# A change to a kernel

A Trainium2 kernel in raw Bass. Each change is traced through the code before it is run; then its result is given, and at the end why.

## The inputs

From the reference program:

~~~python
kernel_name = 'mk_conv_attn_hybrid_d2_conv_nhwc128_e7f0a8'
~~~

The reference program's inputs, by name, type and shape:

~~~text
x: float32 [4, 64, 64, 128]
L0_conv_w_qkv: float32 [128, 384]
L0_conv_w_out: float32 [128, 128]
L0_conv_b_out: float32 [128]
L1_attn_W_qkv: float32 [384, 128]
L1_attn_W_out: float32 [128, 128]
L1_attn_b_out: float32 [128]
L1_attn_gn_w: float32 [128]
L1_attn_gn_b: float32 [128]
L1_ffn_router_w: float32 [128, 8]
L1_ffn_router_b: float32 [8]
L1_ffn_expert_w: float32 [8, 128, 128]
L1_ffn_expert_b: float32 [8, 128]
~~~

## The kernel

This version passes the check below. Parts that the changes do not touch are left out, as marked.

~~~python
import numpy as np
import concourse.bass as bass
from concourse import mybir
from contextlib import ExitStack
F32 = mybir.dt.float32
F32R = mybir.dt.float32r
U32 = mybir.dt.uint32
I32 = mybir.dt.int32
ALU = mybir.AluOpType
ACT = mybir.ActivationFunctionType
X_AX = mybir.AxisListType.X
P = 128
B = 4
N = 64 * 64
C = 128
T = N // P
H = 4
D = C // H
CH = 512
NCH = N // CH
TPB = CH // P
G = 32
EXPERTS = 8
SCALE0 = 10.0
SCALE1 = D ** -0.5
SAFE_BOUND = 40.0
MAGIC = 0x5F3759DF
STEPS = 2 * T
SCORED = STEPS * NCH
LEAD = 1
HEADS = (range(LEAD), range(LEAD, H))
PART = (slice(0, LEAD * CH), slice(LEAD * CH, H * CH))
RING = 6
HEAD = 12
LAG = 5
def aside(jt):
    return jt % 4 == 1
ASIDE = T // 4
ADDED = [jt for jt in range(T) if not aside(jt) and jt > 3]
ADDS = 2 * (2 + len(ADDED))
ADDS0 = 14
DADDS = ASIDE - 1
MERGE0 = 2
FREE0 = 2
NORMALISED = 8
GEN = STEPS * (NCH + 1)
def bank(tile, h):
    return 7 if h < LEAD else tile % 2 * 3 + h - LEAD
def freed_by(tile, p):
    return 2 * tile - 2 if p == 0 else 2 * tile - 3
def slot(jt):
    return (jt - (jt + 2) // 4) % RING
def valued_after(jt, first):
    if first:
        return [jt - LAG] if jt >= LAG else []
    if jt < LAG:
        return [jt - LAG]
    return [] if jt == LAG else [0] if jt == LAG + 1 else [1, 2] if jt == LAG + 2 else [jt - LAG]
def held_before(jt):
    return max(w for w in range(jt - 12, jt) if not aside(w % T) and slot(w % T) == slot(jt))
def adds_until(j):
    if j < 0:
        return adds_until(T + j) - ADDS
    return 2 if j in (0, 2) else 4 if j in (1, 3) else 2 * (3 + ADDED.index(j))
HALF = T // 2
HCH = NCH // 2
NDVE = EXPERTS // 2
EBUF = 3
PRE_LINKS = 31
MIX_LINKS = 141
def hybrid_kernel(nc, x, w_qkv0, w_out0, b_out0, w_qkvT, w_outT, b_out1, gn_w, gn_b, router_w, router_b,
# ... lines 72 to 75 left out
    with ctx:
        def sb(name, shape, dt=F32, stack=ctx):
            return stack.enter_context(nc.sbuf_tensor(name, shape, dt))
        def sem(name):
            return ctx.enter_context(nc.semaphore(name))
        def settle(engine):
            engine.sem_inc(s_settled, 1)
        X = sb("X", [P, T, C])
        XT = sb("XT", [P, N])
        Q = sb("Q", [P, N])
        K = sb("K", [P, N])
        V = sb("V", [P, T, C])
        KE = sb("KE", [P, 3 * N])
        EA = sb("EA", [P, 2, H * CH])
        RM = sb("RM", [P, H, CH])
        XN = sb("XN", [P, T, C])
        E = KE[:, :].rearrange("p (r n) -> p r n", r=RING)
        SQ = KE[:, 0:2 * N].rearrange("p (m n) -> p m n", m=2)
        KT, QE, Z = KE[:, 0:N], KE[:, N:2 * N], KE[:, 2 * N:3 * N]
        QT = EA[:, :, :].rearrange("p k n -> p (k n)")
        ACC = XT[:, :].rearrange("p (g n) -> p g n", g=2)
        DACC = RM[:, :, :].rearrange("p h n -> p (h n)")
        ZX = RM[:, :, :].rearrange("p (k t) n -> p k t n", k=2)
        WQKV = sb("WQKV", [P, 3 * C])
        WOUT0 = sb("WOUT0", [P, C])
        WR = sb("WR", [P, EXPERTS])
        RB = sb("RB", [P, EXPERTS])
        BO0 = sb("BO0", [P, C])
        BO1 = sb("BO1", [P, C])
        GNW = sb("GNW", [P, C])
        GNB = sb("GNB", [P, C])
        EB = sb("EB", [P, TPB, C])
        WEXP = sb("WEXP", [P, EXPERTS, C])
        WQKV1 = sb("WQKV1", [P, 3 * C])
        WOUT1 = sb("WOUT1", [P, C])
        CONST = sb("CONST", [P, 6 * P])
        IDENT = CONST[:, 0:P]
        GAVG = CONST[:, P:2 * P]
        ONES = CONST[:, 2 * P:3 * P]
        NEG = CONST[:, 3 * P:4 * P]
        BLOCK = CONST[:, 4 * P:5 * P]
        RANK = CONST[:, 5 * P:5 * P + EXPERTS]
        ST = sb("ST", [P, T, 6])
        MV = sb("MV", [P, 2])
        SMALL = sb("SMALL", [P, 16])
        KSUM = sb("KSUM", [P, 2])
        SS = sb("SS", [P, 2, NCH])
        MXS = sb("MXS", [P, NCH])
        RT = sb("RT", [P, T])
        RU = sb("RU", [P, T])
        RA = sb("RA", [P, T])
        RY = sb("RY", [P, T])
        MEAN = sb("MEAN", [P, T])
        FLAG = sb("FLAG", [P, 1], I32)
        NIL = sb("NIL", [P, 2, 2])
        PVC = sb("PVC", [P, CH])
        REC = sb("REC", [P, CH])
        SMC = sb("SMC", [P, CH])
        Z2 = sb("Z2", [P, 2, 2 * C])
        NM = sb("NM", [P, T])
        QM = sb("QM", [P, T * H])
        QSUM = sb("QSUM", [P, T * H])
        CTX = sb("CTX", [P, C])
        AT = sb("AT", [P, C])
        AT2 = sb("AT2", [P, C])
        GA = sb("GA", [P, C])
        GB = sb("GB", [P, C])
        L = sb("L", [P, T, EXPERTS])
        PR = sb("PR", [P, T, EXPERTS])
        OH = sb("OH", [P, T, EXPERTS])
        TK = sb("TK", [P, T, EXPERTS])
        GT = sb("GT", [P, T, EXPERTS])
        G32 = sb("G32", [P, T, 32])
        GTT = sb("GTT", [P, NCH, P])
        R1 = sb("R1", [P, 4, T])
        BK8 = ctx.enter_context(nc.psum_tensor("BK8", [P, 8, CH], F32))
        BK = [BK8[:, i, :] for i in range(8)]
        PV, SM = BK[6], BK[7]
# ... lines 154 to 197 left out
        s_mix = sem("s_mix")
        s_x0 = sem("s_x0")
        s_x1 = sem("s_x1")
        s_ln = sem("s_ln")
        s_z_d = sem("s_z_d")
# ... lines 203 to 223 left out
        s_y1 = sem("s_y1")
        s_y2 = sem("s_y2")
        s_bst = sem("s_bst")
        s_gst = sem("s_gst")
        s_route = sem("s_route")
        s_rt = sem("s_rt")
        s_rte = sem("s_rte")
# ... lines 231 to 239 left out
        COMB = T * NDVE
        PAIRS = T // 2 * 3
        def expert_bank(t, part):
            return BK[1 + 2 * (t % EBUF) + part]
        def exps(jt, p):
            return EA[:, jt // 4 % 2, PART[p]] if aside(jt) else E[:, slot(jt), PART[p]]
        def head_exps(jt, h):
            columns = slice(h * CH, (h + 1) * CH)
            return EA[:, jt // 4 % 2, columns] if aside(jt) else E[:, slot(jt), columns]
        def scored(tile, p):
            first = bank(tile, HEADS[p][0])
            return BK8[:, first:first + len(HEADS[p]), :]
        k_order = (*range(HCH, NCH), *range(HCH))
        q_order = (*range(1, NCH), 0)
# ... lines 254 to 267 left out
            def load_x(b):
                for i in range(4):
                    part = slice(i * T // 4 * C, (i + 1) * T // 4 * C)
                    sp.dma_start(XN[:, :, :].rearrange("p t c -> p (t c)")[:, part], x_v[b, :, part]).then_inc(s_x_in[i], 16)
            def store(b):
                for i in range(4):
                    part = slice(i * T // 4 * C, (i + 1) * T // 4 * C)
                    sp.wait_ge(s_zs, b * PAIRS + (i + 1) * PAIRS // 4)
                    sp.dma_start(out_v[b, :, part], X[:, :, :].rearrange("p t c -> p (t c)")[:, part]).then_inc(s_x_out[i], 16)
# ... lines 277 to 306 left out
                def normalise(c):
                    after = b * NCH + c + 1
                    pool.wait_ge(s_rec, after + 1)
                    pool.wait_ge(s_pvc, after + 1)
                    nc.gpsimd.tensor_tensor(Q[:, c * CH:(c + 1) * CH], PVC[:, :], REC[:, :], ALU.mult).then_inc(s_ot, 1)
                def maxima(c):
                    pool.wait_ge(s_gmax, b * GEN + c * STEPS + (STEPS + 1))
                    settle(pool)
                    rm = RM[:, :, :].rearrange("p h n -> p (h n)")
                    nc.gpsimd.partition_all_reduce(rm, rm, P, bass.bass_isa.ReduceOp.max).then_inc(s_gred, 1)
                def accumulate(c, k):
                    chunk = b * NCH + c
                    jt = 4 * k + 1
                    for p in range(2):
                        pool.wait_ge(s_exp, chunk * STEPS + (2 * jt + p + 1))
                        settle(pool)
                        if k == 1:
                            pool.wait_ge(s_adds, chunk * ADDS + (ADDS0 + adds_until(1)))
                            settle(pool)
                        nc.gpsimd.dma_start(DACC[:, PART[p]], EA[:, k % 2, PART[p]], accum_op=ALU.add).then_inc(s_dacc[p], 16)
                    freed(c, k)
                def freed(c, k):
                    for p in range(2):
                        pool.wait_ge(s_dacc[p], (b * NCH + c) * (16 * DADDS) + 16 * k)
                    settle(pool)
                    pool.sem_inc(s_free, 1)
                def added(c, k):
                    pool.wait_ge(s_gadd, (b * NCH + c) * (2 * ASIDE) + 2 * (k + 1))
                    settle(pool)
                    for p in range(2):
                        nc.gpsimd.dma_start(NIL[:, 0, p:p + 1], NIL[:, 1, p:p + 1], accum_op=ALU.add).then_inc(s_dacc[p], 16)
                    freed(c, k)
# ... lines 339 to 375 left out
        def _(act):
            act.sem_inc(s_pvc, 1)
            with act.Fori(0, batches) as b:
# ... lines 379 to 403 left out
                def copy_out(after):
                    act.wait_ge(s_pv, after * T + HEAD)
                    act.wait_ge(s_ot, after)
                    nc.scalar.activation(PVC[:, :], PV, ACT.Copy).then_inc(s_pvc, 1)
# ... lines 408 to 417 left out
                            before = jt - 8 if aside(jt) else held_before(jt)
                            act.wait_ge(s_pv, chunk * T + (HEAD + before + 1))
                            if aside(jt) and jt != 9:
                                act.wait_ge(s_free, chunk * DADDS + (FREE0 + jt // 4 - 2 + (jt < 8)))
                            else:
                                act.wait_ge(s_adds, chunk * ADDS + (ADDS0 + adds_until(before)))
                        act.wait_ge(s_scores, b * SCORED + c * STEPS + (s + 1))
                        nc.scalar.activation(exps(jt, p), scored(c * T + jt, p).rearrange("p a n -> p (a n)"), ACT.Exp,
                                             scale=SCALE0).then_inc(s_exp, 1)
                for c in range(NCH):
                    exponentials(c)
                copy_out(b * NCH + NCH)
                def transposed(done, c):
                    act.wait_ge(s_zT, b * (2 * NCH) + done * NCH + c + 1)
                    nc.scalar.activation(XT[:, c * CH:(c + 1) * CH], BK[c], ACT.Copy).then_inc(s_zc, 1)
                def normed(half):
                    act.wait_ge(s_ln, b * 2 + half + 1)
                    chunks = range(half * HCH, (half + 1) * HCH)
                    for c in chunks[1::2]:
                        for t in range(c * TPB, (c + 1) * TPB):
                            last = nc.scalar.activation(Z[:, t * C:(t + 1) * C], X[:, t, :], ACT.Identity,
                                                        bias=NM[:, t:t + 1], scale=RY[:, t:t + 1])
                        last.then_inc(s_z_a, 1)
                    for c in chunks:
                        transposed(0, c)
                def keys(c):
                    act.wait_ge(s_k1, b * NCH + c + 1)
                    nc.scalar.activation(K[:, c * CH:(c + 1) * CH], BK[c], ACT.Copy).then_inc(s_k1c, 1)
                def values1(c):
                    act.wait_ge(s_v1, b * NCH + c + 1)
                    nc.scalar.activation(V[:, c * TPB:(c + 1) * TPB, :].rearrange("p t c -> p (t c)"), BK[c],
                                         ACT.Copy).then_inc(s_v1c, 1)
                for half in range(2):
                    chunks = range(half * HCH, (half + 1) * HCH)
                    normed(half)
                    for c in chunks:
                        keys(c)
                    if half == 0:
                        for c in chunks:
                            values1(c)
                def q_exponentials(chunks):
                    for c in chunks:
                        act.wait_ge(s_q1s, b * NCH + c + 1)
                        nc.scalar.activation(QE[:, c * CH:(c + 1) * CH], QE[:, c * CH:(c + 1) * CH],
                                             ACT.Exp).then_inc(s_q1e, 1)
                q_exponentials(range(HCH // 2))
                act.wait_ge(s_k1x, b + 1)
                for half in (1, 0):
                    kh = K[:, half * HALF * P:(half + 1) * HALF * P]
                    nc.scalar.activation(kh, kh, ACT.Exp, bias=SMALL[:, 8:9],
                                         accum_out=KSUM[:, half:half + 1]).then_inc(s_k1e, 1)
                for c in range(HCH, NCH):
                    values1(c)
                q_exponentials(range(HCH // 2, HCH))
                for i, c in enumerate(k_order):
                    act.wait_ge(s_kT, b * NCH + i + 1)
                    nc.scalar.activation(KT[:, c * CH:(c + 1) * CH], BK[c], ACT.Copy).then_inc(s_kTc, 1)
                q_exponentials(range(HCH, NCH))
                for i, c in enumerate(q_order):
                    act.wait_ge(s_qT, b * NCH + i + 1)
                    nc.scalar.activation(QT[:, c * CH:(c + 1) * CH], BK[c], ACT.Copy).then_inc(s_qTc, 1)
                for c in range(NCH):
                    transposed(1, c)
                for half in range(2):
                    pr = PR[:, half * HALF:(half + 1) * HALF, :]
                    act.wait_ge(s_rt, b * 2 + half + 1)
                    nc.scalar.activation(pr, pr, ACT.Exp).then_inc(s_rte, 1)
                for t in range(T):
                    if t % HALF == 0:
                        act.wait_ge(s_gate, b * 2 + t // HALF + 1)
                    if t % 2 == 0 and t >= 4:
                        act.wait_ge(s_zs, b * PAIRS + 3 * (t // 2 - 2) + 1)
                    act.wait_ge(s_ex, b * T + t + 1)
                    for e in range(NDVE, EXPERTS):
                        k = slice((e - NDVE) * C, (e - NDVE + 1) * C)
                        last = nc.scalar.activation(ZX[:, t // 2 % 2, t % 2, k], expert_bank(t, 1)[:, k], ACT.Copy,
                                                    scale=GT[:, t, e:e + 1])
                    last.then_inc(s_zx, 1)
        @block.vector
        def _(dve):
            v = nc.vector
            def chain(done, before):
                n = [0]
                def link(instruction):
                    n[0] += 1
                    instruction.then_inc(done, 1)
                    dve.wait_ge(done, before + n[0])
                return link, n
            def rsqrt(link, y, a, n):
                t, u = RT[:, 0:n], RU[:, 0:n]
                link(v.tensor_scalar(t.bitcast(U32), a.bitcast(U32), 1, None, ALU.logical_shift_right))
                link(v.tensor_scalar(y.bitcast(I32), t.bitcast(I32), -1.0, float(MAGIC), ALU.mult, ALU.add))
                for _ in range(3):
                    link(v.tensor_tensor(u, y, y, ALU.mult))
                    link(v.scalar_tensor_tensor(u, u, -0.5, a, ALU.mult, ALU.mult))
                    link(v.scalar_tensor_tensor(y, u, 1.5, y, ALU.add, ALU.mult))
            def statistics(c):
                for t in range(c * TPB, (c + 1) * TPB):
                    last = v.bn_stats(ST[:, t, :], X[:, t, :])
                return last
            def deviations(mix_link, half, last):
                mix_link(last)
                tiles = slice(half * HALF, (half + 1) * HALF)
                me, qe, mo, qo = (ST[:, tiles, i] for i in (1, 2, 4, 5))
                ra, rt, ru = RA[:, 0:HALF], RT[:, 0:HALF], RU[:, 0:HALF]
                v.tensor_tensor(ru, qe, qo, ALU.add)
                mix_link(v.tensor_tensor(ra, me, mo, ALU.subtract))
                v.tensor_scalar(ru, ru, 1.0 / C, 1e-5, ALU.mult, ALU.add)
                mix_link(v.tensor_tensor(rt, ra, ra, ALU.mult))
                mix_link(v.scalar_tensor_tensor(ra, rt, 0.25, ru, ALU.mult, ALU.add))
                rsqrt(mix_link, RY[:, tiles], ra, HALF)
            def layernorm(mix_link, half, last):
                mix_link(last)
                tiles = slice(half * HALF, (half + 1) * HALF)
                me, qe, mo, qo = (ST[:, tiles, i] for i in (1, 2, 4, 5))
                mean, ra, rt, ru = MEAN[:, tiles], RA[:, 0:HALF], RT[:, 0:HALF], RU[:, 0:HALF]
                v.tensor_tensor(mean, me, mo, ALU.add)
                v.tensor_tensor(ru, qe, qo, ALU.add)
                mix_link(v.tensor_tensor(ra, me, mo, ALU.subtract))
                v.tensor_scalar(mean, mean, 0.5, None, ALU.mult)
                v.tensor_scalar(ru, ru, 1.0 / C, 1e-5, ALU.mult, ALU.add)
                mix_link(v.tensor_tensor(rt, ra, ra, ALU.mult))
                mix_link(v.scalar_tensor_tensor(ra, rt, 0.25, ru, ALU.mult, ALU.add))
                rsqrt(mix_link, RY[:, tiles], ra, HALF)
                v.scalar_tensor_tensor(NM[:, tiles], mean, -1.0, RY[:, tiles], ALU.mult, ALU.mult).then_inc(s_ln, 1)
                for c in range(half * HCH, (half + 1) * HCH, 2):
                    for t in range(c * TPB, (c + 1) * TPB):
                        last = v.tensor_scalar(Z[:, t * C:(t + 1) * C], X[:, t, :], MEAN[:, t:t + 1], RY[:, t:t + 1],
                                               ALU.subtract, ALU.mult)
                    last.then_inc(s_z_d, 1)
            dve.sem_inc(s_adds, ADDS0)
            dve.sem_inc(s_merge, MERGE0)
            dve.sem_inc(s_rec, 1)
            dve.sem_inc(s_gmax, 1)
            dve.wait_ge(s_const, 12 * 16)
            dve.wait_ge(s_cmean, 1)
            for i in range(2):
                w = WEXP[:, i * NDVE:(i + 1) * NDVE, :].rearrange("p e c -> p (e c)")
                v.tensor_tensor(w, BK[i], w, ALU.add)
            v.tensor_tensor(WR[:, :], BK[2][:, 0:EXPERTS], WR[:, :], ALU.add).then_inc(s_centred, 1)
            with dve.Fori(0, batches) as b:
                pre_link, pre_n = chain(s_pre, b * PRE_LINKS)
                for c in (*range(1, NCH), 0):
                    if c:
                        dve.wait_ge(s_xT, b * NCH + c + 1)
                    else:
                        dve.wait_ge(s_raw0, b + 1)
                    last = v.bn_stats(ST[:, c, :], BK[c])
                pre_link(last)
                settle(dve)
                v.bn_aggr(MV[:, :], ST[:, 0:NCH, :].rearrange("p a s -> p (a s)")).then_inc(s_cst, 1)
                dve.wait_ge(s_gm, b * 3 + 1)
                pre_link(v.tensor_copy(SMALL[:, 0:1], BK[0][:, 0:1]))
                pre_link(v.tensor_tensor(SMALL[:, 1:2], MV[:, 0:1], SMALL[:, 0:1], ALU.subtract))
                v.scalar_tensor_tensor(SMALL[:, 2:3], SMALL[:, 1:2], SMALL[:, 1:2], MV[:, 1:2],
                                       ALU.mult, ALU.add).then_inc(s_cst, 1)
                dve.wait_ge(s_gm, b * 3 + 2)
                pre_link(v.tensor_scalar(RA[:, 0:1], BK[0][:, 1:2], 1e-5, None, ALU.add))
                rsqrt(pre_link, SMALL[:, 3:4], RA[:, 0:1], 1)
                v.scalar_tensor_tensor(SMALL[:, 4:5], SMALL[:, 0:1], -1.0, SMALL[:, 3:4],
                                       ALU.mult, ALU.mult).then_inc(s_gn, 1)
                for c in range(0, NCH, 2):
                    v.tensor_scalar(XT[:, c * CH:(c + 1) * CH], XT[:, 0:CH] if c == 0 else BK[c],
                                    SMALL[:, 0:1], SMALL[:, 3:4], ALU.subtract, ALU.mult).then_inc(s_xn_dve, 1)
                def q_maximum(c):
                    dve.wait_ge(s_sq, b * NCH + c + 1)
                    return v.reduce_max(MXS[:, c:c + 1], SQ[:, 1, c * CH:(c + 1) * CH], X_AX)
                for c in range(NCH):
                    dve.wait_ge(s_proj, b * (3 * NCH) + c + 1)
                    v.tensor_copy(K[:, c * CH:(c + 1) * CH], BK[c]).then_inc(s_copied, 1)
                for c in range(NCH):
                    if c % 2 == 0:
                        dve.wait_ge(s_proj, b * (3 * NCH) + NCH + c + 1)
                        v.tensor_copy(Q[:, c * CH:(c + 1) * CH], BK[c]).then_inc(s_copied, 1)
                    if c:
                        q_maximum(c - 1)
                pre_link(q_maximum(NCH - 1))
                v.reduce_max(RA[:, 2:3], MXS[:, :], X_AX)
                pre_link(v.reduce_sum(RA[:, 0:2], SS[:, :, :], X_AX))
                pre_link(v.tensor_scalar(RA[:, 0:3], RA[:, 0:3], 1e-24, None, ALU.max))
                rsqrt(pre_link, SMALL[:, 6:9], RA[:, 0:3], 3)
                v.tensor_tensor(SMALL[:, 9:10], SMALL[:, 6:7], SMALL[:, 7:8], ALU.mult)
                pre_link(v.tensor_tensor(SMALL[:, 10:11], SMALL[:, 7:8], SMALL[:, 8:9], ALU.mult))
                v.tensor_tensor(SMALL[:, 14:15], SMALL[:, 10:11], RA[:, 2:3], ALU.mult).then_inc(s_bound, 1)
                first, others = slice(0, CH), slice(CH, N)
                v.tensor_scalar(Q[:, first], Q[:, first], SMALL[:, 9:10], None, ALU.mult).then_inc(s_qs, 1)
                dve.wait_ge(s_gm, b * 3 + 3)
                pre_link(v.reduce_max(SMALL[0:1, 15:16], BK[7][0:1, 0:H], X_AX))
                v.tensor_scalar(FLAG[0:1, :], SMALL[0:1, 15:16], SCALE1 * safe_bound / SCALE0, None,
                                ALU.is_gt).then_inc(s_flag, 1)
                dve.wait_ge(s_qh, b * (NCH // 2) + NCH // 2)
                v.tensor_scalar(Q[:, others], Q[:, others], SMALL[:, 9:10], None, ALU.mult).then_inc(s_qs, 1)
                dve.wait_ge(s_flag, b + 1)
                dve.wait_ge(s_bias, b * 4 + 1)
                assert pre_n[0] == PRE_LINKS, pre_n
                def maxima(first):
                    for s in range(STEPS):
                        jt, p = s // 2, s % 2
                        dve.wait_ge(s_gscore, first + (s + 1))
                        rm = RM[:, HEADS[p][0]:HEADS[p][-1] + 1, :]
                        if jt == 0:
                            v.tensor_copy(rm, scored(0, p)).then_inc(s_gmax, 1)
                        else:
                            dve.wait_ge(s_gmax, first + s)
                            v.tensor_tensor(rm, scored(0, p), rm, ALU.max).then_inc(s_gmax, 1)
                def merge(chunk, par, safe):
                    if not safe:
                        dve.wait_ge(s_adds, chunk * ADDS + ADDS0)
                        dve.sem_inc(s_merge, 2)
                        return
                    dve.wait_ge(s_free, chunk * DADDS + FREE0)
                    for p in range(2):
                        acc = ACC[:, par, PART[p]]
                        dve.wait_ge(s_adds, chunk * ADDS + (ADDS0 + p - 1))
                        v.tensor_tensor(acc, acc, DACC[:, PART[p]], ALU.add).then_inc(s_merge, 1)
                def reciprocals(after, ready, row_sums):
                    dve.wait_ge(ready, after)
                    dve.wait_ge(s_ot, after)
                    v.reciprocal(REC[:, :], row_sums).then_inc(s_rec, 1)
                def attend(c, safe):
                    chunk, par = b * NCH + c, c % 2
                    def before(work):
                        if c:
                            work()
                    def direct(jt):
                        for p in range(2):
                            acc = ACC[:, par, PART[p]]
                            dve.wait_ge(s_exp, chunk * STEPS + 2 * jt + p + 1)
                            dve.wait_ge(s_adds, chunk * ADDS + (ADDS0 + adds_until(jt - 1) + p - 1))
                            v.tensor_tensor(acc, acc, exps(jt, p), ALU.add).then_inc(s_gadd, 1)
# ... lines 648 to 672 left out
                                dve.wait_ge(s_gadd, chunk * (2 * ASIDE) + 2 * (jt // 4) + p + 1)
                            dve.wait_ge(s_adds, chunk * ADDS + (ADDS0 + 2 * (2 + i) + p - 1))
                            v.tensor_tensor(acc, acc, exps(jt, p), ALU.add).then_inc(s_adds, 1)
                    if not safe and c + 1 < NCH:
                        maxima(b * GEN + c * STEPS + STEPS)
                settle(dve)
                general = dve.value_load(FLAG[0:1, 0:1], min_val=0, max_val=1)
                with dve.If(general):
                    maxima(b * GEN)
                    for c in range(NCH):
                        attend(c, False)
                    dve.sem_inc(s_gmax, STEPS)
                    dve.wait_ge(s_scores, b * SCORED + SCORED)
                    v.memset(DACC, 0.0).then_inc(s_zero, 1)
                with dve.Else():
                    dve.sem_inc(s_zero, 1)
                    dve.sem_inc(s_gmax, GEN)
                    dve.sem_inc(s_gadd, NCH * 2 * ASIDE)
                    for c in range(NCH):
                        attend(c, True)
                mix_link, mix_n = chain(s_mix, b * MIX_LINKS)
                dve.wait_ge(s_bias, b * 4 + 4)
                def onto_x(ready, done, c):
                    dve.wait_ge(ready, b * NCH + c + 1)
                    part = X[:, c * TPB:(c + 1) * TPB, :].rearrange("p t c -> p (t c)")
                    v.tensor_tensor(part, BK[c], part, ALU.add).then_inc(done, 1)
                def onto_x_and_normed(ready, done, half):
                    first = half * HCH
                    for c in range(first, first + HCH):
                        onto_x(ready, done, c)
                        if c == 1 and ready is s_y0:
                            dve.wait_ge(s_zero, b + 1)
                            merge(b * NCH + NCH, 1, True)
                        if c > first:
                            dve.wait_ge(done, b * NCH + c)
                            statistics(c - 1)
                    dve.wait_ge(done, b * NCH + first + HCH)
                    layernorm(mix_link, half, statistics(first + HCH - 1))
                onto_x_and_normed(s_y0, s_x0, 0)
                dve.sem_inc(s_smc, 1)
                reciprocals(b * NCH + NCH, s_sum, SM)
                onto_x_and_normed(s_y0, s_x0, 1)
                def k_maxima(chunks):
                    for c in chunks:
                        dve.wait_ge(s_k1c, b * NCH + c + 1)
                        v.reduce_max(MXS[:, c:c + 1], K[:, c * CH:(c + 1) * CH], X_AX).then_inc(s_k1m, 1)
                def q_shifted(chunks):
                    for c in chunks:
                        g = slice(c * TPB * H, (c + 1) * TPB * H)
                        dve.wait_ge(s_q1, b * NCH + c + 1)
                        q = BK[c].rearrange("p (g d) -> p g d", d=D)
                        e = QE[:, c * CH:(c + 1) * CH].rearrange("p (g d) -> p g d", d=D)
                        mix_link(v.reduce_max(QM[:, g], q, X_AX))
                        v.tensor_tensor(e, q, QM[:, g].unsqueeze(2).to_broadcast([P, TPB * H, D]),
                                        ALU.subtract).then_inc(s_q1s, 1)
                def q_summed(places):
                    for c in q_order[places]:
                        g = slice(c * TPB * H, (c + 1) * TPB * H)
                        dve.wait_ge(s_q1e, b * NCH + c + 1)
                        mix_link(v.reduce_sum(QSUM[:, g], QE[:, c * CH:(c + 1) * CH].rearrange("p (g d) -> p g d", d=D), X_AX))
                        v.reciprocal(QSUM[:, g], QSUM[:, g]).then_inc(s_q1r, 1)
                k_maxima(range(HCH))
                q_shifted(range(HCH // 2))
                k_maxima(range(HCH, NCH))
                dve.wait_ge(s_k1m, b * NCH + NCH)
                mix_link(v.reduce_max(SMALL[:, 10:11], MXS[:, :], X_AX))
                v.tensor_scalar(SMALL[:, 8:9], SMALL[:, 10:11], -1.0, None, ALU.mult).then_inc(s_k1x, 1)
                q_shifted(range(HCH // 2, HCH))
                q_summed(slice(0, HCH - 1))
                q_shifted(range(HCH, NCH))
                q_summed(slice(HCH - 1, HCH))
                dve.wait_ge(s_k1e, b * 2 + 2)
                mix_link(v.tensor_tensor(SMALL[:, 9:10], KSUM[:, 0:1], KSUM[:, 1:2], ALU.add))
                mix_link(v.reciprocal(SMALL[:, 11:12], SMALL[:, 9:10]))
                dve.wait_ge(s_ctx, b * 2 + 1)
                v.scalar_tensor_tensor(CTX[:, :], BK[0][:, 0:C], SMALL[:, 11:12], BLOCK,
                                       ALU.mult, ALU.mult).then_inc(s_at, 1)
                q_summed(slice(HCH, NCH))
                dve.wait_ge(s_ctx, b * 2 + 2)
                v.scalar_tensor_tensor(AT[:, :], BO1[:, :], 1.0 / H, BK[0][:, C:2 * C],
                                       ALU.mult, ALU.add).then_inc(s_at, 1)
                mix_link(v.memset(G32[:, :, :], 0.0))
                for i, c in enumerate(q_order):
                    dve.wait_ge(s_y1, b * NCH + i + 1)
                    last = v.bn_stats(ST[:, c, :], BK[c])
                mix_link(last)
                settle(dve)
                v.bn_aggr(MV[:, :], ST[:, 0:NCH, :].rearrange("p a s -> p (a s)")).then_inc(s_bst, 1)
                dve.wait_ge(s_gst, b * 2 + 1)
                mix_link(v.tensor_copy(SMALL[:, 0:1], BK[0][:, 0:1]))
                mix_link(v.tensor_tensor(SMALL[:, 1:2], MV[:, 0:1], SMALL[:, 0:1], ALU.add))
                v.scalar_tensor_tensor(SMALL[:, 2:3], SMALL[:, 1:2], SMALL[:, 1:2], MV[:, 1:2],
                                       ALU.mult, ALU.add).then_inc(s_bst, 1)
                dve.wait_ge(s_gst, b * 2 + 2)
                mix_link(v.tensor_scalar(RA[:, 0:1], BK[0][:, 1:2], -1.0, 1e-5, ALU.mult, ALU.add))
                rsqrt(mix_link, SMALL[:, 3:4], RA[:, 0:1], 1)
                mix_link(v.tensor_scalar(GA[:, :], GNW[:, :], SMALL[:, 3:4], None, ALU.mult))
                v.scalar_tensor_tensor(GB[:, :], GA[:, :], SMALL[:, 0:1], GNB[:, :], ALU.mult, ALU.add)
                mix_link(v.tensor_tensor(AT2[:, :], AT[:, :], GA[:, :], ALU.mult))
                v.scalar_tensor_tensor(AT2[:, :], GB[:, :], 1.0 / H, AT2[:, :], ALU.mult, ALU.add).then_inc(s_at, 1)
                for half in range(2):
                    chunks = range(half * HCH, (half + 1) * HCH)
                    for c in chunks:
                        onto_x(s_y2, s_x1, c)
                    for c in chunks:
                        dve.wait_ge(s_x1, b * NCH + c + 1)
                        last = statistics(c)
                    deviations(mix_link, half, last)
                def over(x2):
                    return x2.unsqueeze(2).to_broadcast([P, HALF, EXPERTS])
                def rows(x3, half):
                    return x3[:, half * HALF:(half + 1) * HALF]
                def logits(half):
                    l = rows(L, half)
                    bank = BK[7 * half][:, 0:HALF * EXPERTS].rearrange("p (t e) -> p t e", e=EXPERTS)
                    dve.wait_ge(s_route, b * 2 + half + 1)
                    mix_link(v.tensor_tensor(l, bank, over(rows(RY, half)), ALU.mult))
                    mix_link(v.tensor_tensor(l, l, RB[:, :].unsqueeze(1).to_broadcast([P, HALF, EXPERTS]), ALU.add))
                    mix_link(v.reduce_max(rows(R1[:, 0, :], half), l, X_AX))
                    v.tensor_tensor(rows(PR, half), l, over(rows(R1[:, 0, :], half)), ALU.subtract).then_inc(s_rt, 1)
                rank = RANK.unsqueeze(1).to_broadcast([P, HALF, EXPERTS])
                def probabilities(half):
                    pr, total = rows(PR, half), rows(R1[:, 1, :], half)
                    dve.wait_ge(s_rte, b * 2 + half + 1)
                    mix_link(v.reduce_sum(total, pr, X_AX))
                    mix_link(v.reciprocal(total, total))
                    mix_link(v.tensor_tensor(pr, pr, over(total), ALU.mult))
                def pick(half, best, onehot):
                    pr, top, best, onehot = (rows(x, half) for x in (PR, R1[:, 0, :], R1[:, best, :], onehot))
                    mix_link(v.reduce_max(best, pr, X_AX))
                    mix_link(v.tensor_tensor(onehot, pr, over(best), ALU.is_equal))
                    mix_link(v.tensor_tensor(onehot, onehot, rank, ALU.mult))
                    mix_link(v.reduce_max(top, onehot, X_AX))
                    mix_link(v.tensor_tensor(onehot, rank, over(top), ALU.is_equal))
                def second(half):
                    pr = rows(PR, half)
                    mix_link(v.scalar_tensor_tensor(pr, rows(OH, half), -2.0, pr, ALU.mult, ALU.add))
                    pick(half, 3, TK)
                def gates(half):
                    total, p1, p2 = (rows(R1[:, i, :], half) for i in (1, 2, 3))
                    oh, tk = rows(OH, half), rows(TK, half)
                    mix_link(v.tensor_tensor(total, p1, p2, ALU.add))
                    mix_link(v.reciprocal(total, total))
                    v.tensor_tensor(p1, p1, total, ALU.mult)
                    mix_link(v.tensor_tensor(p2, p2, total, ALU.mult))
                    v.tensor_tensor(oh, oh, over(p1), ALU.mult)
                    mix_link(v.tensor_tensor(tk, tk, over(p2), ALU.mult))
                    g = rows(G32, half)[:, :, 0:EXPERTS]
                    mix_link(v.tensor_tensor(g, oh, tk, ALU.add))
                    v.tensor_tensor(rows(GT, half), g, over(rows(RY, half)), ALU.mult).then_inc(s_gate, 1)
                def gates_out(half):
                    dve.wait_ge(s_gtT, b * 2 + half + 1)
                    v.tensor_copy(GTT[:, HCH * half:HCH * (half + 1), :].rearrange("p a n -> p (a n)"),
                                  BK[7 * half]).then_inc(s_gtc, 1)
                def combine(c):
                    part = X[:, c * TPB:(c + 1) * TPB, :].rearrange("p t c -> p (t c)")
                    dve.wait_ge(s_ebm, b * NCH + c + 1)
                    v.tensor_tensor(part, BK[7 * (c // HCH)], part, ALU.add).then_inc(s_eba, 1)
                    dve.wait_ge(s_eba, b * NCH + c + 1)
                    for t in range(c * TPB, (c + 1) * TPB):
                        dve.wait_ge(s_ex, b * T + t + 1)
                        for e in range(NDVE):
                            if e:
                                dve.wait_ge(s_comb, b * COMB + t * NDVE + e)
                            v.scalar_tensor_tensor(X[:, t, :], expert_bank(t, 0)[:, e * C:(e + 1) * C],
                                                   GT[:, t, e:e + 1], X[:, t, :], ALU.mult, ALU.add).then_inc(s_comb, 1)
                logits(0)
                probabilities(0)
                pick(0, 2, OH)
                second(0)
                gates(0)
                logits(1)
                gates_out(0)
                combine(0)
                probabilities(1)
                pick(1, 2, OH)
                combine(1)
                second(1)
                combine(2)
                gates(1)
                gates_out(1)
                combine(3)
                for c in range(HCH, NCH):
                    combine(c)
                assert mix_n[0] == MIX_LINKS, mix_n
        @block.tensor
        def _(pe):
            def mm(o, lhsT, rhs, start=True, stop=True, shared=False):
                return nc.tensor.matmul(o, lhsT, rhs, start=start, stop=stop, skip_group_check=shared)
            def transposes(dst, src, c):
                for t in range(c * TPB, (c + 1) * TPB):
                    last = nc.tensor.transpose(dst[:, (t % TPB) * P:(t % TPB + 1) * P], src(t), IDENT)
                return last
            pe.sem_inc(s_pv, HEAD)
            pe.wait_ge(s_const, 12 * 16)
            pe.wait_ge(s_eb, TPB * 16)
            for i in range(2):
                mm(BK[i], NEG, WEXP[:, i * NDVE:(i + 1) * NDVE, :].rearrange("p e c -> p (e c)"))
            mm(BK[2][:, 0:EXPERTS], NEG, WR[:, :]).then_inc(s_cmean, 1)
            pe.wait_ge(s_centred, 1)
            with pe.Fori(0, batches) as b:
                with pe.If(b):
                    pe.wait_ge(s_comb, b * COMB)
                    pe.wait_ge(s_zx, b * T)
                    settle(pe)
                for c in range(NCH):
                    if c % 2 == 0:
                        pe.wait_ge(s_x_in[c // 2], b * 16 + 16)
                    transposes(BK[c], lambda t: XN[:, t, :], c).then_inc(s_xT, 1)
                pe.wait_ge(s_raw0, b + 1)
                pe.wait_ge(s_cst, b * 2 + 1)
                mm(BK[0][:, 0:1], GAVG, MV[:, 0:1]).then_inc(s_gm, 1)
                pe.wait_ge(s_cst, b * 2 + 2)
                mm(BK[0][:, 1:2], GAVG, SMALL[:, 2:3]).then_inc(s_gm, 1)
                def projected(c, m):
                    mm(BK[c], WQKV[:, m * C:(m + 1) * C], XT[:, c * CH:(c + 1) * CH]).then_inc(s_proj, 1)
                for c in range(NCH):
                    if c % 2:
                        pe.wait_ge(s_xn_act, b * 4 + (c + 1) // 2)
                    else:
                        pe.wait_ge(s_xn_dve, b * 4 + c // 2 + 1)
                    projected(c, 1)
                for c in range(NCH):
                    pe.wait_ge(s_copied, b * (NCH + NCH // 2) + c + 1)
                    projected(c, 0)
                for c in range(NCH):
                    if c % 2:
                        pe.wait_ge(s_qh, b * (NCH // 2) + c // 2 + 1)
                    else:
                        pe.wait_ge(s_copied, b * (NCH + NCH // 2) + NCH + c // 2 + 1)
                    if c == NCH - 2:
                        pe.wait_ge(s_bound, b + 1)
                        pe.wait_ge(s_qh, b * (NCH // 2) + NCH // 2)
                        mm(BK[7][0:1, 0:H], SMALL[:, 14:15], BLOCK[:, 0:P:D]).then_inc(s_gm, 1)
                    if c == NCH - 1:
                        pe.wait_ge(s_flag, b + 1)
                    for t in range(c * TPB, (c + 1) * TPB):
                        last = mm(BK[c][:, (t % TPB) * C:(t % TPB + 1) * C], XT[:, t * P:(t + 1) * P], WQKV[:, 2 * C:3 * C])
                    last.then_inc(s_proj, 1)
                def scores(tile, p, safe):
                    c, jt = tile // T, tile % T
                    for h in HEADS[p]:
                        rows = slice(D * h, D * h + D)
                        last = mm(BK[bank(tile, h)], K[rows, jt * P:(jt + 1) * P], Q[rows, c * CH:(c + 1) * CH], stop=safe)
                    if not safe:
                        for h in HEADS[p]:
                            last = mm(BK[bank(tile, h)], NEG, RM[:, h, :], start=False)
                    last.then_inc(s_scores, 1)
                def maxima(c):
                    for s in range(STEPS):
                        jt, p = s // 2, s % 2
                        pe.wait_ge(s_gmax, b * GEN + c * STEPS + (s + 1))
                        for h in HEADS[p]:
                            rows = slice(D * h, D * h + D)
                            last = mm(BK[bank(0, h)], K[rows, jt * P:(jt + 1) * P], Q[rows, c * CH:(c + 1) * CH])
                        last.then_inc(s_gscore, 1)
                    pe.wait_ge(s_gred, b * (NCH + 1) + c + 1)
                def values(jt):
                    for h in range(H):
                        last = mm(PV[D * h:D * h + D, :], V[:, jt, D * h:D * h + D], head_exps(jt, h),
                                  start=(jt == 0), stop=(jt == T - 1))
                    last.then_inc(s_pv, 1)
                def sums(after, par, place):
                    pe.wait_ge(s_merge, after * 2 + MERGE0)
                    pe.wait_ge(s_rec, after)
                    for h in range(H):
                        a = ACC[:, par, h * CH:(h + 1) * CH]
                        last = mm(place[D * h:D * h + D, :], ONES[:, 0:D], a)
                    last.then_inc(s_sum, 1)
                def valued(tile):
                    c, jt = tile // T, tile % T
                    if jt == 0 and c:
                        pe.wait_ge(s_smc, b * NCH + c)
                    elif jt == 0:
                        pe.wait_ge(s_pvc, b * NCH + 1)
                    pe.wait_ge(s_exp, b * (STEPS * NCH) + (2 * tile + 2))
                    values(jt)
# ... lines 950 to 979 left out
                def tiles(lhsT, rhs, signal, before=None, onto=None):
                    for c in range(NCH):
                        if before:
                            before(c)
                        for t in range(c * TPB, (c + 1) * TPB):
                            last = mm(BK[c][:, (t % TPB) * C:(t % TPB + 1) * C], lhsT(t), rhs(t))
                        last.then_inc(signal, 1)
                def project(c):
                    for t in range(c * TPB, (c + 1) * TPB):
                        last = mm(BK[c][:, (t % TPB) * C:(t % TPB + 1) * C], Q[:, t * P:(t + 1) * P], WOUT0[:, :])
                    last.then_inc(s_y0, 1)
# ... lines 991 to 999 left out
                def transposed(c):
                    if c % 2:
                        pe.wait_ge(s_z_a, b * (NCH // 2) + c // 2 + 1)
                    else:
                        pe.wait_ge(s_z_d, b * (NCH // 2) + c // 2 + 1)
                    transposes(BK[c], lambda t: Z[:, t * C:(t + 1) * C], c).then_inc(s_zT, 1)
                def token_major(c, weights, signal):
                    for t in range(c * TPB, (c + 1) * TPB):
                        last = mm(BK[c][:, (t % TPB) * C:(t % TPB + 1) * C], XT[:, t * P:(t + 1) * P], weights)
                    last.then_inc(signal, 1)
                for half in range(2):
                    chunks = range(half * HCH, (half + 1) * HCH)
                    for c in chunks:
                        transposed(c)
                    for c in chunks:
                        pe.wait_ge(s_zc, b * (2 * NCH) + c + 1)
                        mm(BK[c], WQKV1[:, C:2 * C], XT[:, c * CH:(c + 1) * CH]).then_inc(s_k1, 1)
                    if half == 0:
                        pe.wait_ge(s_ot, b * NCH + NCH + 1)
                        project(7)
                    for c in chunks:
                        pe.wait_ge(s_k1c, b * NCH + c + 1)
                        token_major(c, WQKV1[:, 2 * C:3 * C], s_v1)
                    if half == 0:
                        for c in chunks:
                            pe.wait_ge(s_v1c, b * NCH + c + 1)
                            token_major(c, WQKV1[:, 0:C], s_q1)
# ... lines 1027 to 1058 left out
                pe.wait_ge(s_at, b * 3 + 3)
                tiles(lambda t: QT[:, t * P:(t + 1) * P], lambda t: AT2[:, :], s_y2)
                for half in range(2):
                    for c in range(half * HCH, (half + 1) * HCH):
                        pe.wait_ge(s_x1, b * NCH + c + 1)
                        transposes(BK[c], lambda t: X[:, t, :], c).then_inc(s_zT, 1)
                    pe.wait_ge(s_zc, b * (2 * NCH) + NCH + (half + 1) * HCH)
# ... lines 1066 to 1069 left out
                def gates(half):
                    pe.wait_ge(s_gate, b * 2 + half + 1)
                    for k in range(HCH):
                        a = HCH * half + k
                        last = nc.tensor.transpose(BK[7 * half][:, k * P:(k + 1) * P],
                                                   G32[:, TPB * a:TPB * (a + 1), :].rearrange("p t e -> p (t e)"), IDENT)
                    last.then_inc(s_gtT, 1)
                def biases(c):
                    if c % HCH == 0:
                        pe.wait_ge(s_gtc, b * 2 + c // HCH + 1)
                    else:
                        pe.wait_ge(s_eba, b * NCH + c)
                    for t in range(TPB):
                        last = mm(BK[7 * (c // HCH)][:, t * C:(t + 1) * C], GTT[:, c, :], EB[:, t, :])
                    last.then_inc(s_ebm, 1)
# ... lines 1085 to 1100 left out
_INS = ["x", "L0_conv_w_qkv", "L0_conv_w_out", "L0_conv_b_out", "L1_attn_W_qkv", "L1_attn_W_out", "L1_attn_b_out",
        "L1_attn_gn_w", "L1_attn_gn_b", "L1_ffn_router_w", "L1_ffn_router_b", "L1_ffn_expert_w", "L1_ffn_expert_b"]
def constants():
    i = np.arange(P)
    per = C // G
    rank = np.zeros((P, P))
    rank[:, 0:EXPERTS] = EXPERTS - np.arange(EXPERTS)
    return np.concatenate([
        np.eye(P), (i[:, None] // per == i[None, :] // per) / per, np.ones((P, P)), np.full((P, P), -1.0 / P),
        (i[:, None] // D == i[None, :] // D) * SCALE1, rank], axis=1).astype(np.float32)
def kernel(**inputs):
# ... lines 1112 to 1119 left out
    for n, a in given.items():
        arrays[f"in_{n}"] = np.ascontiguousarray(a)
        args.append(nc.dram_tensor(f"in_{n}", a.shape, mybir.dt.from_np(a.dtype), kind="ExternalInput").ap())
    args.append(nc.dram_tensor("out_0", (B, 64, 64, C), F32, kind="ExternalOutput").ap())
    hybrid_kernel(nc, *args)
    r = run_bass_kernel_spmd(nc, [arrays], core_ids=[0])
    return np.asarray(r.results[0]["out_0"])
~~~

## The check

Each version is built for the chip and then run in the instruction-level simulator with its race detector on. The run must end, and the outputs must be finite and agree with the reference within bounds. A version can fail by a data race, a semaphore race, a deadlock, NaN or inf, wrong values, a read of memory that it has not written, or a refusal by the build. The simulator fills memory that was never written with NaN and refuses most reads of bytes that still belong to an earlier tile. The race detector takes semaphore waits and drains, with what follows from them, as order. Queue order serves between TensorE's matmuls and transposes, except in the row-tile case below; on another engine it does not order a compute instruction's write after an earlier compute instruction's read, whatever the distance. It also counts as data races, when nothing orders them, two engines on one PSUM bank and 32-partition quadrant, reads included; two matmuls from different row tiles of one tiling mode into one bank and quadrant; and two Pool instructions in which different Q7 cores both read or both write the same 16 partitions, the cores being counted from each operand's start partition. A wait on an engine's compute instruction covers its earlier compute instructions. Most reads of SBUF or PSUM bytes last written under another tensor's name are refused, padding included.

## Change 1, to the kernel above

~~~diff
--- before.py
+++ after.py
@@ -515,8 +515,7 @@
                 for t in range(c * TPB, (c + 1) * TPB):
                     last = v.bn_stats(ST[:, t, :], X[:, t, :])
                 return last
-            def deviations(mix_link, half, last):
-                mix_link(last)
+            def deviations(mix_link, half):
                 tiles = slice(half * HALF, (half + 1) * HALF)
                 me, qe, mo, qo = (ST[:, tiles, i] for i in (1, 2, 4, 5))
                 ra, rt, ru = RA[:, 0:HALF], RT[:, 0:HALF], RU[:, 0:HALF]
@@ -770,14 +769,17 @@
                 v.scalar_tensor_tensor(GB[:, :], GA[:, :], SMALL[:, 0:1], GNB[:, :], ALU.mult, ALU.add)
                 mix_link(v.tensor_tensor(AT2[:, :], AT[:, :], GA[:, :], ALU.mult))
                 v.scalar_tensor_tensor(AT2[:, :], GB[:, :], 1.0 / H, AT2[:, :], ALU.mult, ALU.add).then_inc(s_at, 1)
-                for half in range(2):
-                    chunks = range(half * HCH, (half + 1) * HCH)
-                    for c in chunks:
-                        onto_x(s_y2, s_x1, c)
-                    for c in chunks:
+                def half_statistics(half):
+                    for c in range(half * HCH, (half + 1) * HCH):
                         dve.wait_ge(s_x1, b * NCH + c + 1)
                         last = statistics(c)
-                    deviations(mix_link, half, last)
+                    mix_link(last)
+                for c in range(HCH):
+                    onto_x(s_y2, s_x1, c)
+                half_statistics(0)
+                for c in range(HCH, NCH):
+                    onto_x(s_y2, s_x1, c)
+                deviations(mix_link, 0)
                 def over(x2):
                     return x2.unsqueeze(2).to_broadcast([P, HALF, EXPERTS])
                 def rows(x3, half):
@@ -837,10 +839,12 @@
                             v.scalar_tensor_tensor(X[:, t, :], expert_bank(t, 0)[:, e * C:(e + 1) * C],
                                                    GT[:, t, e:e + 1], X[:, t, :], ALU.mult, ALU.add).then_inc(s_comb, 1)
                 logits(0)
+                half_statistics(1)
                 probabilities(0)
                 pick(0, 2, OH)
                 second(0)
                 gates(0)
+                deviations(mix_link, 1)
                 logits(1)
                 gates_out(0)
                 combine(0)
~~~

### Trace

1. The diff, hunk by hunk.
- Hunk 1: `deviations` loses its `last` parameter and its opening `mix_link(last)`. It still touches ST (read), RA, RT, RU, RY and s_mix.
- Hunk 2: the loop over halves becomes `half_statistics(half)`, which waits on s_x1, runs bn_stats from X to ST and does one `mix_link(last)`. The order is now onto_x 0..3, half_statistics(0), onto_x 4..7, deviations(0).
- Hunk 3: half_statistics(1) comes after `logits(0)`, and `deviations(mix_link, 1)` comes after `gates(0)`, before `logits(1)`.

2. Hunk 1: does the link count still match `assert mix_n[0] == MIX_LINKS`? Each half formerly had one link for the statistics plus the rest of `deviations`. In the rest, ra, rt and ra again are linked (3), and `rsqrt` links 2 + 3*3 = 11. Now `half_statistics` gives the 1 and `deviations` the 14, twice each. The total stays 141. The base `b * MIX_LINKS` therefore stays right in every batch. `layernorm` keeps its own `mix_link(last)`, and the two calls of `deviations` printed are both changed to the new signature.

3. Is s_mix open to a semaphore race? `link` increments on an instruction and at once waits for `before + n[0]`. Between the statistics link and the first link of deviations(0) lie four onto_x, which increment s_x1 only. Between logits(0)'s links and half_statistics(1)'s link there is a PR subtract, which increments s_rt. At most one s_mix increment is outstanding at any time, so each wait is met by one increment only.

4. ST: does anything read ST before its writer has finished, now that the link is elsewhere?
- Half 0: statistics of chunks 0..3 write ST tiles 0..15; `mix_link(last)` waits on the last bn_stats, and a wait on an engine's compute instruction covers its earlier compute instructions. deviations(0) reads tiles 0..15 after that.
- Half 1: chunks 4..7 write tiles 16..31, linked inside `half_statistics(1)`; deviations(1) reads after many further links.
- Writes after reads: tiles 0..7 were read by the second `bn_aggr` (`s_bst`), and DVE then waited on `s_gst`, which PE can raise only after s_bst under the printed first matmul order of the matching pre-phase; the PE lines of this part are left out. That piece is untouched by the change. Tiles 16..31 were last read by layernorm(1), whose reads precede linked instructions. Closed by those links.

5. RA, RT, RU: both deviations calls use columns 0:16 of the same scratch. deviations(0) begins with the unlinked `v.tensor_tensor(ru, qe, qo, ALU.add)`. The preceding user of RU is the n = 1 `rsqrt` for SMALL[:,3:4], each instruction of which was linked. Inside, ru's first write is covered by the link on `ra`; ru's rewrite is covered by the link on `rt`; then `ra` is formed. deviations(1) starts after deviations(0) ended with the linked y of `rsqrt`. Between them, logits, probabilities, pick, second and gates use L, PR, R1, OH, TK, G32, GT and RY, none of RA, RT, RU. No scratch value has to live across.

6. RY: who reads it, and is each half ready?
- `logits(0)` multiplies by `rows(RY, half)` = columns 0..15, written by deviations(0), whose last instruction is linked. Good.
- `gates(0)` ends with the unlinked `v.tensor_tensor(rows(GT, half), g, over(rows(RY, half)), ALU.mult).then_inc(s_gate, 1)`, reading RY columns 0..15. deviations(1) follows immediately. Does it overwrite a byte still being read? Its RY writes go to columns 16..31, and its other writes go to RU, RA, RT. Disjoint.
- `logits(1)` reads columns 16..31 after deviations(1)'s final link. `gates(1)` comes later still.
- Before deviations(1), columns 16..31 hold the layernorm value; a reader there would give wrong values. logits(0) and gates(0) slice half 0 only, so none exists among the printed lines. ACT's `scale=RY[:, t:t+1]` belongs to `normed`, before the attention section; its products pass through PE and back (s_zT, s_zc, s_k1c) before s_y2.

7. X: statistics(1) now reads X chunks 4..7 after logits(0). Its trips wait `s_x1 >= b*8 + 5` up to `b*8 + 8`, met by onto_x 4..7, already issued by DVE. Is X changed in between? The writers are `combine`, first called after gates_out(0), and Pool's s_zs work, whose lines are left out. ZX for tiles 16 and up needs ACT's `act.wait_ge(s_gate, b * 2 + t // HALF + 1)` with value 2, raised by gates(1), long after the statistics link. Tile 0's X is read by statistics(0), linked before any gate. PE's transposes of X only read. In X, then, reads still precede the writes.

8. Could a deadlock arise from logits(0) coming before half 1's statistics? `s_route` for half 0 needs PE's transposes of chunks 0..3 (s_x1 up to 4) and s_zc from ACT. All eight onto_x stand before logits(0), so PE's half 1 transposes can also run. Where PE's router lines (1066 to 1069) are left out, they could wait only on what DVE has raised as before: the moved instructions raise s_mix alone. ACT runs all eight `transposed(1, c)` and then waits s_rt; logits(0) raises it without needing anything from the moved work. probabilities(0) waits s_rte, which follows. deviations(1) waits only s_mix. No circle.

9. PSUM: the moved work touches ST, X and scratch in SBUF only. The relative order of onto_x reading BK[4..7] and PE writing them is still governed by s_y2 and s_x1; logits(0) still reads BK[0] after s_route. Moving deviations(0) later adds no bank access.

10. Neighbours of the added calls. half_statistics(1) follows the unlinked PR subtract of logits(0), which reads L and R1 and writes PR; bn_stats writes ST and reads X, so nothing overlaps, and ACT may exponentiate PR meanwhile. second(0)'s linked results sit before gates(0). Operands all start at partition 0, so the VectorE hang that the Trainium skill ties to two SBUF inputs in different quadrants does not arise. Names: `half_statistics` is defined before its calls, has its own `last`, and `rows` or `over` are not needed by `deviations`.

11. Weighing. No fault was found. The arithmetic per half is unaltered, counts agree and the scratch is sequenced by links. The riskiest new access is deviations(1) writing RY columns 16..31 beside the in-flight GT product of gates(0); it is closed by `tiles = slice(half * HALF, (half + 1) * HALF)` against `rows(RY, half)`. What remains uncertain is a left-out line that might lean on the older order, which nothing printed suggests. The forecast is a pass.

Verdict before the run: it passes the check (chance of passing: 94 in 100).

### Result

The version passed the check. It also gave the right result on a Trainium2 chip.

## Why change 1 passed

A near version failed with a data race:

~~~text
RaceCondition: Single-core race (core 0)
READ(R1) without proper synchronization with prior op WRITE(R1) which is DVE instruction #695, but this READ is only synchronized with DVE instructions through #694.
Prior Instruction I-16296 : DVE TensorReduce wait:S[s_rte]>=R[DVE_tmp_16040] out=[dt.float32@R1_set+32:[[128, 128], [1, 16]]] in=[dt.float32@PR_set:[[256, 128], [8, 16], [1, 8]]] op=AluOpType.add axis=AxisListType.X  update:S[s_mix]++1
Current Instruction I-16300 : DVE Reciprocal wait:S[s_mix]>=R[DVE_tmp_16297] out=[dt.float32@R1_set+32:[[128, 128], [1, 16]]] in=[dt.float32@R1_set+32:[[128, 128], [1, 16]]]  update:S[s_mix]++1
~~~

From that version to this one:

~~~diff
--- before.py
+++ after.py
@@ -516,6 +516,5 @@
                     last = v.bn_stats(ST[:, t, :], X[:, t, :])
                 return last
-            def deviations(mix_link, half, last):
-                mix_link(last)
+            def deviations(mix_link, half):
                 tiles = slice(half * HALF, (half + 1) * HALF)
                 me, qe, mo, qo = (ST[:, tiles, i] for i in (1, 2, 4, 5))
@@ -775,11 +774,11 @@
                         dve.wait_ge(s_x1, b * NCH + c + 1)
                         last = statistics(c)
-                    return last
+                    mix_link(last)
                 for c in range(HCH):
                     onto_x(s_y2, s_x1, c)
-                last = half_statistics(0)
+                half_statistics(0)
                 for c in range(HCH, NCH):
                     onto_x(s_y2, s_x1, c)
-                deviations(mix_link, 0, last)
+                deviations(mix_link, 0)
                 def over(x2):
                     return x2.unsqueeze(2).to_broadcast([P, HALF, EXPERTS])
@@ -841,10 +840,10 @@
                                                    GT[:, t, e:e + 1], X[:, t, :], ALU.mult, ALU.add).then_inc(s_comb, 1)
                 logits(0)
-                last = half_statistics(1)
+                half_statistics(1)
                 probabilities(0)
                 pick(0, 2, OH)
                 second(0)
                 gates(0)
-                deviations(mix_link, 1, last)
+                deviations(mix_link, 1)
                 logits(1)
                 gates_out(0)
~~~

The place most easily broken is the s_mix chain. `link` counts an increment in `n[0]`, attaches it to the instruction it is given, and waits for that count. The wait proves that instruction complete only if no later-numbered increment runs earlier in the queue. The code decides this rule. `mix_link(last)` inside `half_statistics` keeps it: the bn_stats increment and its wait stand together, before `probabilities(0)` adds links.

The near version returned `last` and linked it in `deviations(mix_link, 1, last)`, after `gates(0)`. The increment sat on the earlier bn_stats, yet was numbered only then. From that bn_stats on, s_mix ran one ahead of the count, so each wait up to that late link could pass one link early. The message shows the first pair: I-16296, the `reduce_sum` into `total`, writes R1, and I-16300, the reciprocal, reads it although its s_mix wait covers only DVE instructions through #694, while the write is #695. The VectorE page says queue order does not make such a same-engine read safe.

Half 0 escaped in the near version: only four `onto_x`, which increment s_x1, stand between its statistics and `deviations(mix_link, 0, last)`. The kernel before the change linked `last` at the top of `deviations`, called directly after the statistics.

The trace in hindsight. Step 3 decided it: `link` increments and at once waits, so one s_mix increment is outstanding at a time; that is what the near version broke. Step 8 is false in "without needing anything from the moved work": `logits(0)` reads `rows(RY, half)`, written by deviations(0), which the change also moves; that call waits only on s_mix, so no circle follows. The count in step 2 holds: 3 + 11 = 14 links, plus 1 for the statistics. Steps 4, 7 and 8 leaned on left-out PE or Pool lines; the pass settles those doubts for the simulator, and the chip gave the right result too. Step 11 ranked the RY access riskiest, although the chain was the tighter spot.

To carry over. When statistics are split from the code that consumes them, check that a chained increment is attached and waited for before any later link of the same semaphore is issued; an increment on an earlier instruction, numbered later, lets the waits between pass early.
